# SP feed of the dense blocks and edge attributes rewritten to load ahead, with a shorter loop and three peeled groups

A Trainium2 kernel in raw Bass, reviewed for correctness before it was run.

## The reference

~~~python
import numpy as np
import jax
import jax.numpy as jnp
def _softmax(x, axis=-1):
    return jax.nn.softmax(x, axis=axis)
def _gelu(x):
    return jax.nn.gelu(x, approximate=True)
def _silu(x):
    return jax.nn.silu(x)
def _sigmoid(x):
    return jax.nn.sigmoid(x)
def _layernorm(x, axis=-1, eps=1e-05):
    m = jnp.mean(x, axis=axis, keepdims=True)
    v = jnp.var(x, axis=axis, keepdims=True)
    return (x - m) / jnp.sqrt(v + eps)
def _scatter_add(tgt, idx, src, axis=0):
    return tgt.at[idx].add(src)
def _segment_sum(src, seg, n):
    return jax.ops.segment_sum(src, seg, n)
kernel_name = 'mk_gnn_resnorm_d4_gnn_r64_8df693'
def setup_inputs(seed: int=0):
    np.random.seed(seed)
    _w = jnp.asarray
    def _rec_inputs():
        import jax
        import jax.numpy as jnp
        _gk = jax.random.key(seed)
        x = -0.000202 + 1 * jax.random.normal(jax.random.fold_in(_gk, 1), (100000, 64), jnp.float32)
        src = jax.random.randint(jax.random.fold_in(_gk, 2), (25000,), 0, 100000, jnp.int32)
        dst = jnp.minimum((100000 * jax.random.uniform(jax.random.fold_in(_gk, 3), (25000,)) ** 2.0).astype(jnp.int32), 99999)
        _o = jnp.argsort(dst, stable=True)
        src = src[_o]
        dst = dst[_o]
        edge_attr_16 = 1.36993e-05 + 0.999972 * jax.random.normal(jax.random.fold_in(_gk, 12), (25000, 16), jnp.float32)
        edge_weight = jax.random.uniform(jax.random.fold_in(_gk, 14), (25000,), jnp.float32, 0.0, 0.999999)
        return (x, src, dst, edge_attr_16, edge_weight)
    x, src, dst, edge_attr_16, edge_weight = _rec_inputs()
    def _L0_gnn_setup():
        import jax, jax.numpy as jnp
        import numpy as np
        N = 100000
        E = 20000
        D_IN = 64
        D_OUT = 64
        D_EDGE = 16
        NEG_SLOPE = 0.01
        key = jax.random.key(seed)
        ks = jax.random.split(key, 8)
        x = jax.random.normal(ks[0], (N, D_IN), dtype=jnp.float32)
        edge_attr = jax.random.normal(ks[1], (E, D_EDGE), dtype=jnp.float32)
        src = jax.random.randint(ks[2], (E,), 0, N, dtype=jnp.int32)
        dst = jax.random.randint(ks[3], (E,), 0, N, dtype=jnp.int32)
        W1 = jax.random.normal(ks[4], (D_OUT, D_IN + D_EDGE), dtype=jnp.float32) * (2.0 / (D_OUT + D_IN + D_EDGE)) ** 0.5
        W2 = jax.random.normal(ks[5], (D_OUT, D_IN), dtype=jnp.float32) * (2.0 / (D_OUT + D_IN)) ** 0.5
        attn = jax.random.normal(ks[6], (D_OUT + D_IN,), dtype=jnp.float32) * (2.0 / (1 + D_OUT + D_IN)) ** 0.5
        bias = jnp.zeros((D_OUT,), dtype=jnp.float32)
        return {'x': x, 'edge_attr': edge_attr, 'src': src, 'dst': dst, 'W1': W1, 'W2': W2, 'attn': attn, 'bias': bias}
    _L0_gnn_all = _L0_gnn_setup()
    _L0_gnn_in = {k: v for k, v in _L0_gnn_all.items() if k in ('W1', 'W2', 'attn', 'bias')}
    del _L0_gnn_all
    def _L1_gnn_setup():
        import jax, jax.numpy as jnp
        import numpy as np
        N = 100000
        E = 25000
        D = 64
        LN_EPS = 1e-05
        def _layernorm(h, g, b):
            mu = jnp.mean(h, axis=-1, keepdims=True)
            var = jnp.var(h, axis=-1, keepdims=True)
            return (h - mu) * jax.lax.rsqrt(var + LN_EPS) * g + b
        key = jax.random.key(seed)
        ks = jax.random.split(key, 12)
        s = 1.0 / np.sqrt(D)
        x = jax.random.normal(ks[0], (N, D), dtype=jnp.float32)
        edge_index = jax.random.randint(ks[1], (2, E), 0, N, dtype=jnp.int32)
        routing_factor = jax.random.uniform(ks[2], (E,), dtype=jnp.float32)
        return {'x': x, 'edge_index': edge_index, 'routing_factor': routing_factor, 'W_phys': jax.random.normal(ks[3], (D, D), dtype=jnp.float32) * s, 'W_neur': jax.random.normal(ks[4], (D, D), dtype=jnp.float32) * s, 'att_w': jax.random.normal(ks[5], (2 * D,), dtype=jnp.float32) * s, 'channel_fusion': jnp.float32(0.5), 'mlp_w1': jax.random.normal(ks[6], (2 * D, D), dtype=jnp.float32) * s, 'mlp_b1': jnp.zeros((2 * D,), dtype=jnp.float32), 'mlp_w2': jax.random.normal(ks[7], (D, 2 * D), dtype=jnp.float32) / np.sqrt(2 * D), 'mlp_b2': jnp.zeros((D,), dtype=jnp.float32), 'ln1_g': jnp.ones((D,), dtype=jnp.float32), 'ln1_b': jnp.zeros((D,), dtype=jnp.float32), 'ln2_g': jnp.ones((D,), dtype=jnp.float32), 'ln2_b': jnp.zeros((D,), dtype=jnp.float32)}
    _L1_gnn_all = _L1_gnn_setup()
    _L1_gnn_in = {k: v for k, v in _L1_gnn_all.items() if k in ('W_phys', 'W_neur', 'att_w', 'channel_fusion', 'mlp_w1', 'mlp_b1', 'mlp_w2', 'mlp_b2', 'ln1_g', 'ln1_b', 'ln2_g', 'ln2_b')}
    del _L1_gnn_all
    def _L2_gnn_setup():
        import jax, jax.numpy as jnp
        import numpy as np
        N_NODES = 100000
        IN_FEATS = 64
        OUT_FEATS = 64
        N_EDGES = 18750
        def _symmetric_normalization(edge_index, num_nodes):
            row, col = (edge_index[0], edge_index[1])
            ones = jnp.ones(row.shape[0], dtype=jnp.float32)
            deg = jax.ops.segment_sum(ones, row, num_segments=num_nodes)
            deg_inv_sqrt = jnp.where(deg > 0, jax.lax.rsqrt(jnp.maximum(deg, 1.0)), 0.0)
            return deg_inv_sqrt[row] * deg_inv_sqrt[col]
        key = jax.random.key(seed)
        k1, k2, k3, k4 = jax.random.split(key, 4)
        x = jax.random.normal(k1, (N_NODES, IN_FEATS), dtype=jnp.float32)
        edge_index = jax.random.randint(k2, (2, N_EDGES), 0, N_NODES, dtype=jnp.int64)
        W = jax.random.normal(k3, (OUT_FEATS, IN_FEATS), dtype=jnp.float32) / np.sqrt(IN_FEATS)
        b = jax.random.normal(k4, (OUT_FEATS,), dtype=jnp.float32) * 0.01
        return {'x': x, 'edge_index': edge_index, 'W': W, 'b': b}
    _L2_gnn_all = _L2_gnn_setup()
    _L2_gnn_in = {k: v for k, v in _L2_gnn_all.items() if k in ('W', 'b')}
    del _L2_gnn_all
    def _L3_gnn_setup():
        import jax, jax.numpy as jnp
        import numpy as np
        N = 100000
        NNZ = 25000
        D = 64
        key = jax.random.key(seed)
        k1, k2, k3, k4 = jax.random.split(key, 4)
        x = jax.random.normal(k1, (N, D), dtype=jnp.float32)
        row = jax.random.randint(k2, (NNZ,), 0, N, dtype=jnp.int64)
        col = jax.random.randint(k3, (NNZ,), 0, N, dtype=jnp.int64)
        value = jax.random.uniform(k4, (NNZ,), dtype=jnp.float32)
        return {'x': x, 'row': row, 'col': col, 'value': value, 'size': N}
    _L3_gnn_all = _L3_gnn_setup()
    _L3_gnn_in = {k: v for k, v in _L3_gnn_all.items() if k in ()}
    del _L3_gnn_all
    return {'x': x, 'src': src, 'dst': dst, 'edge_attr_16': edge_attr_16, 'edge_weight': edge_weight, 'L0_gnn_W1': _L0_gnn_in['W1'], 'L0_gnn_W2': _L0_gnn_in['W2'], 'L0_gnn_attn': _L0_gnn_in['attn'], 'L0_gnn_bias': _L0_gnn_in['bias'], 'L1_gnn_W_phys': _L1_gnn_in['W_phys'], 'L1_gnn_W_neur': _L1_gnn_in['W_neur'], 'L1_gnn_att_w': _L1_gnn_in['att_w'], 'L1_gnn_channel_fusion': _L1_gnn_in['channel_fusion'], 'L1_gnn_mlp_w1': _L1_gnn_in['mlp_w1'], 'L1_gnn_mlp_b1': _L1_gnn_in['mlp_b1'], 'L1_gnn_mlp_w2': _L1_gnn_in['mlp_w2'], 'L1_gnn_mlp_b2': _L1_gnn_in['mlp_b2'], 'L1_gnn_ln1_g': _L1_gnn_in['ln1_g'], 'L1_gnn_ln1_b': _L1_gnn_in['ln1_b'], 'L1_gnn_ln2_g': _L1_gnn_in['ln2_g'], 'L1_gnn_ln2_b': _L1_gnn_in['ln2_b'], 'L2_gnn_W': _L2_gnn_in['W'], 'L2_gnn_b': _L2_gnn_in['b']}
def reference(x, src, dst, edge_attr_16, edge_weight, L0_gnn_W1, L0_gnn_W2, L0_gnn_attn, L0_gnn_bias, L1_gnn_W_phys, L1_gnn_W_neur, L1_gnn_att_w, L1_gnn_channel_fusion, L1_gnn_mlp_w1, L1_gnn_mlp_b1, L1_gnn_mlp_w2, L1_gnn_mlp_b2, L1_gnn_ln1_g, L1_gnn_ln1_b, L1_gnn_ln2_g, L1_gnn_ln2_b, L2_gnn_W, L2_gnn_b):
    import jax
    import jax.numpy as jnp
    def _L0_gnn_ref(x, edge_attr, src, dst, W1, W2, attn, bias):
        import jax, jax.numpy as jnp
        import numpy as np
        N = 100000
        E = 20000
        D_IN = 64
        D_OUT = 64
        D_EDGE = 16
        NEG_SLOPE = 0.01
        x_t = x @ W2.T
        x_l = x[src]
        x_r = x[dst]
        f_srt = jnp.concatenate([x_l, edge_attr], axis=-1) @ W1.T
        e = jax.nn.leaky_relu(jnp.concatenate([f_srt, x_r], axis=-1), NEG_SLOPE)
        logits = e @ attn
        seg_max = jax.ops.segment_max(logits, dst, num_segments=N)
        seg_max = jnp.where(jnp.isfinite(seg_max), seg_max, 0.0)
        expd = jnp.exp(logits - seg_max[dst])
        denom = jax.ops.segment_sum(expd, dst, num_segments=N)
        alpha = expd / denom[dst]
        msgs = x_t[src] * alpha[:, None]
        h = jax.ops.segment_sum(msgs, dst, num_segments=N)
        return h + bias
    def _L1_gnn_ref(x, edge_index, routing_factor, W_phys, W_neur, att_w, channel_fusion, mlp_w1, mlp_b1, mlp_w2, mlp_b2, ln1_g, ln1_b, ln2_g, ln2_b):
        import jax, jax.numpy as jnp
        import numpy as np
        N = 100000
        E = 25000
        D = 64
        LN_EPS = 1e-05
        def _layernorm(h, g, b):
            mu = jnp.mean(h, axis=-1, keepdims=True)
            var = jnp.var(h, axis=-1, keepdims=True)
            return (h - mu) * jax.lax.rsqrt(var + LN_EPS) * g + b
        src, dst = (edge_index[0], edge_index[1])
        x_src = x[src]
        att_scores = x_src @ att_w[:D] + x[dst] @ att_w[D:]
        seg_max = jax.ops.segment_max(att_scores, dst, num_segments=N)
        e = jnp.exp(att_scores - seg_max[dst])
        denom = jax.ops.segment_sum(e, dst, num_segments=N)
        att = e / denom[dst]
        phys = routing_factor[:, None] * (x_src @ W_phys.T)
        neur = x_src @ W_neur.T
        alpha = jax.nn.sigmoid(channel_fusion)
        messages = att[:, None] * (alpha * phys + (1.0 - alpha) * neur)
        out = jax.ops.segment_sum(messages, dst, num_segments=N)
        h = _layernorm(jax.nn.gelu(out, approximate=False) + x, ln1_g, ln1_b)
        m = jax.nn.gelu(h @ mlp_w1.T + mlp_b1, approximate=False) @ mlp_w2.T + mlp_b2
        return _layernorm(m + h, ln2_g, ln2_b)
    def _L2_gnn_ref(x, edge_index, W, b):
        import jax, jax.numpy as jnp
        import numpy as np
        N_NODES = 100000
        IN_FEATS = 64
        OUT_FEATS = 64
        N_EDGES = 18750
        def _symmetric_normalization(edge_index, num_nodes):
            row, col = (edge_index[0], edge_index[1])
            ones = jnp.ones(row.shape[0], dtype=jnp.float32)
            deg = jax.ops.segment_sum(ones, row, num_segments=num_nodes)
            deg_inv_sqrt = jnp.where(deg > 0, jax.lax.rsqrt(jnp.maximum(deg, 1.0)), 0.0)
            return deg_inv_sqrt[row] * deg_inv_sqrt[col]
        row, col = (edge_index[0], edge_index[1])
        edge_attr = _symmetric_normalization(edge_index, N_NODES)
        msgs = x[col] * edge_attr[:, None]
        h = jax.ops.segment_sum(msgs, row, num_segments=N_NODES)
        return h @ W.T + b
    def _L3_gnn_ref(x, row, col, value, size):
        import jax, jax.numpy as jnp
        import numpy as np
        N = 100000
        NNZ = 25000
        D = 64
        gathered = value[:, None] * x[col]
        y = jax.ops.segment_sum(gathered, row, num_segments=size)
        return y
    edge_index = jnp.stack([src, dst])
    x = _layernorm(x + _L0_gnn_ref(x, edge_attr_16, src, dst, L0_gnn_W1, L0_gnn_W2, L0_gnn_attn, L0_gnn_bias), axis=-1)
    x = _layernorm(x + _L1_gnn_ref(x, edge_index, edge_weight, L1_gnn_W_phys, L1_gnn_W_neur, L1_gnn_att_w, L1_gnn_channel_fusion, L1_gnn_mlp_w1, L1_gnn_mlp_b1, L1_gnn_mlp_w2, L1_gnn_mlp_b2, L1_gnn_ln1_g, L1_gnn_ln1_b, L1_gnn_ln2_g, L1_gnn_ln2_b), axis=-1)
    x = _layernorm(x + _L2_gnn_ref(x, edge_index, L2_gnn_W, L2_gnn_b), axis=-1)
    x = _layernorm(x + _L3_gnn_ref(x, src, dst, edge_weight, 100000), axis=-1)
    return x
_drawn_inputs = setup_inputs
def setup_inputs(seed=0):
    import zlib
    import numpy as np
    out = dict(_drawn_inputs(seed))
    spreads = {'L0_gnn_bias': (0.0, 0.1),
     'L1_gnn_mlp_b1': (0.0, 0.1),
     'L1_gnn_mlp_b2': (0.0, 0.1),
     'L1_gnn_ln1_g': (1.0, 0.2),
     'L1_gnn_ln1_b': (0.0, 0.1),
     'L1_gnn_ln2_g': (1.0, 0.2),
     'L1_gnn_ln2_b': (0.0, 0.1)}
    factors = {'L1_gnn_att_w': 4.118, 'L2_gnn_b': 4.396}
    for name, (base, spread) in spreads.items():
        noise = np.random.default_rng([zlib.crc32(name.encode()), seed]).standard_normal(out[name].shape)
        drawn = base * np.exp(spread * noise) if base else spread * noise
        out[name] = jnp.asarray(drawn.astype(out[name].dtype))
    for name, factor in factors.items():
        out[name] = (out[name] * factor).astype(out[name].dtype)
    return out
~~~

## The kernel before

This version passed the check below.

Parts that the change does not touch are left out, as marked.

~~~python
import concourse.bass as bass
from concourse import mybir
from contextlib import ExitStack
fp32 = mybir.dt.float32
bf16 = mybir.dt.bfloat16
i32 = mybir.dt.int32
ALU = mybir.AluOpType
ACT = mybir.ActivationFunctionType
AX = mybir.AxisListType
def gnn_resnorm_kernel(nc, x, src, dst, edge_attr, edge_weight, W1, W2, attn, bias0, W_phys, W_neur, att_w,
                       fusion, mlp_w1, mlp_b1, mlp_w2, mlp_b2, ln1_g, ln1_b, ln2_g, ln2_b, L2_W, L2_b, out):
    N, D = x.shape
    E, DE = edge_attr.shape
    HID = mlp_w1.shape[0]
    P = 125
    TC = E // P
    GC = 8
    NGR = TC // GC
    Q = GC // 2
    EW = Q * P
    NB = 1024
    NBLK = -(-N // NB)
    R = 16
    NT = 128 * R
    NTILE = -(-N // NT)
    K = 2
    HB = 782
    HH = HB // 2
    EPS = 1e-5
    NEG = -1e30
    SKIP = 1 << 22
    agg0 = nc.dram_tensor("agg0", (N, D), fp32).ap()
    x2tab = nc.dram_tensor("x2tab", (N, D), fp32).ap()
    acc2 = nc.dram_tensor("acc2", (N, K * D), fp32).ap()
    acc3 = nc.dram_tensor("acc3", (N, K * D), fp32).ap()
    distab = nc.dram_tensor("distab", (128 * HB,), fp32).ap()
# ... lines 37 to 39 left out
    with ctx:
        def sb(name, shape, dt=fp32):
            return ctx.enter_context(nc.sbuf_tensor(name, shape, dt))
# ... lines 43 to 49 left out
        rows = sb("rows", [D, P + 1])
        ends = sb("ends", [P, 4])
        row_flags = sb("row_flags", [D, 4, P])
        ident, blk_j, blk_c, low = (sb(n, [128, 128]) for n in ("ident", "blk_j", "blk_c", "low"))
# ... lines 54 to 61 left out
        LANES = range(2)
# ... lines 63 to 72 left out
        ps = ctx.enter_context(nc.psum_tensor("ps", [128, 8 * 512], fp32))
# ... lines 74 to 88 left out
        w_e = in_ag(Q * 128).rearrange("p (w c) -> p w c", w=Q)
        w1e_s, w1e_t, w1d, w2s = in_ag(DE), in_ag(D), in_ag(128), in_ag(HID)
        g_d = [in_ag(GC * D) for _ in LANES]
        ea_s = [in_ag(GC * DE) for _ in LANES]
        iota_lo, iota_hi = in_ag(128), in_ag(HB)
        oh_lo = [in_ag(64).bitcast(bf16) for _ in LANES]
# ... lines 95 to 109 left out
        LOADED = 16 * (2 * 7 + 2 + 2 * 5 + 2 * 5 + 3 + 3 + 4)
        names = {}
        def S(name):
            if name not in names:
                names[name] = ctx.enter_context(nc.semaphore(name))
# ... lines 115 to 117 left out
        def grp(a, g):
            return a[:, bass.ds(g * GC, GC)]
        def xg(g):
            return xdt[:, bass.ds(g * EW, EW)]
        def xsg(g):
            return xsf[0:P, bass.ds(g * (GC * D), GC * D)]
        def bc(a, d):
            return a.unsqueeze(2).broadcast_to((a.shape[0], a.shape[1], d))
        def t3(a, c=GC):
            return a.rearrange("p (c d) -> p c d", c=c)
        block = ctx.enter_context(nc.Block())
        def groups(eng, body):
            with eng.Fori(0, NGR // 2) as i:
                body(0, i, 2 * i)
                body(1, i, 2 * i + 1)
            body(0, NGR // 2, NGR - 1)
        def group_pairs(eng, steps):
            with eng.Fori(0, NGR // 2) as i:
                both(steps(eng, 0, i, 2 * i), steps(eng, 1, i, 2 * i + 1))
            both(steps(eng, 0, NGR // 2, NGR - 1))
        def of_parity(par):
            return (NGR + 1 - par) // 2
        def both(*programs):
            at = [next(p) for p in programs]
            while any(a is not None for a in at):
                j = min((j for j in range(len(at)) if at[j] is not None), key=lambda j: at[j])
                at[j] = next(programs[j], None)
        assert NBLK == 2 * (2 * NGR - 1)
        def turn(loop, g):
            return loop * (NGR - 1) + g
        def row(loop, g, l):
            if loop == 1 and isinstance(g, int) and l == 1:
                return N - NB
            return (2 * turn(loop, g) + l) * NB
        def groups_and_blocks(eng, loop, edges, dense):
            def body(par, i, g):
                if loop == 0 and isinstance(g, int):
                    both(edges(eng, par, i, g))
                else:
                    both(*(dense(eng, l, turn(loop, g)) for l in LANES), edges(eng, par, i, g))
            groups(eng, body)
        def mlp_pe(pe, h, l, n, c, w, w4, pl, bg):
            yield h + 1
# ... lines 161 to 187 left out
        def mlp_act(act, h, l, n, c, w, pl, bg, stored=None):
            yield h + 2
            act.wait_ge(S(f"mlp_m1{l}"), n + 1)
            if stored is not None:
                act.wait_ge(S(f"blk_st{l}"), stored)
            nc.scalar.activation(b_gl[l][:, :].rearrange("p (b f) -> p b f", b=2)[:, :, 0:w],
# ... lines 194 to 269 left out
        g_x = [b_gl[l][:, 512:1024] for l in LANES]
        def dense_load(sp, l, n, row):
            sp.wait_ge(S(f"blk_t1{l}"), n)
            sp.dma_start(xin[l][:, :], x[bass.ds(row, NB), :].rearrange("(p t) d -> p (t d)", p=128)).then_inc(
                S(f"blk_in{l}"), 16)
        def dense_store(sp, l, n, row):
            sp.wait_ge(S(f"blk_xo{l}"), n + 1)
            sp.dma_start(x2tab[bass.ds(row, NB), :].rearrange("(p t) d -> p (t d)", p=128), g_x[l]).then_inc(
                S(f"blk_st{l}"), 16)
        def end_phase(eng, k):
            eng.drain().then_inc(S("phase"), 1)
            eng.wait_ge(S("phase"), 3 * k)
        def scores0_pe(pe, par, i, g):
            yield 0
            pe.wait_ge(S(f"gathered{par}"), 16 * 2 * GC * (i + 1))
            pe.wait_ge(S(f"ea_in{par}"), 16 * (i + 1))
            pe.wait_ge(S("scores_out"), g)
            for q in range(Q):
# ... lines 288 to 291 left out
            pe.wait_ge(S("s0_xs"), g + 1)
            nc.tensor.transpose(psE[0][:, 0:P], ea_s[par][0:P, :], ident[0:P, 0:P]).then_inc(S("s0_ea_ps"), 1)
            yield 6
            pe.wait_ge(S("s0_xd"), g + 1)
# ... lines 296 to 318 left out
        def scores0_dve(dve, par, i, g):
            yield 2
            dve.wait_ge(S("s0_t"), g + 1)
            nc.vector.tensor_copy(xg(g), psE[1][:, 0:EW]).then_inc(S("s0_xd"), 1)
            nc.vector.tensor_copy(xsg(g), g_s[par][0:P, :]).then_inc(S(f"rows0_used{par}"), 1)
            nc.vector.tensor_copy(ix_a[par][:, :], grp(src_i, g + 2))
            nc.vector.tensor_copy(ix_b[par][:, :], grp(dst_i, g + 2)).then_inc(S(f"idx{par}"), 1)
# ... lines 326 to 335 left out
        def carries_pe(pe, k, n):
            pe.wait_ge(S("seg_ends"), k)
            nc.tensor.transpose(psA[0][0:n, 0:P], edge_col[:, 0:n], ident[0:P, 0:P]).then_inc(S("seg_rows_ps"), 1)
            pe.wait_ge(S("seg_rows"), k)
            src_rows = rows[0:n, 0:P] if k % 2 == 1 else rows[0:n, 1:P + 1]
            nc.tensor.transpose(psB[0][0:P, 0:n], src_rows, ident[0:n, 0:n]).then_inc(S("seg_carry_ps"), 1)
        def carries_dve(dve, k, n, flags, start, op0, op1):
            dve.wait_ge(S("seg_rows_ps"), k)
            if k % 2 == 1:
                nc.vector.memset(rows[0:n, 0:1], start)
                o, a, b = rows[0:n, 1:P + 1], row_flags[0:n, flags, :], psA[0][0:n, 0:P]
            else:
                nc.vector.memset(rows[0:n, P:P + 1], start)
                o, a, b = rows[0:n, 0:P][:, ::-1], row_flags[0:n, flags, ::-1], psA[0][0:n, 0:P][:, ::-1]
# ... lines 350 to 353 left out
        def softmax_dve(dve, m, step):
# ... lines 355 to 359 left out
            def scan(o, a, b, init, op0, op1, back):
                f = (lambda v: v[:, ::-1]) if back else (lambda v: v)
                own(nc.vector.tensor_tensor_scan(f(o), f(a), f(b), init, op0, op1))
            scan(sm1[:, :], pen_f[:, :], score[:, :], NEG, ALU.add, ALU.max, False)
# ... lines 364 to 386 left out
        def sums_dve(dve, m, step):
# ... lines 388 to 394 left out
            def scan_all(flags, back):
# ... lines 396 to 400 left out
                else:
                    U = 8
                    with dve.Fori(0, D // U) as i:
                        for u in range(U):
                            scan(ag[0:P, bass.ds(i * U + u, 1), :].rearrange("p o t -> p (o t)"), flags[:, :])
                own(dve.drain())
            def add_carry(run):
                U = 8
                with dve.Fori(0, D // U) as i:
                    for u in range(U):
                        a = ag[0:P, bass.ds(i * U + u, 1), :].rearrange("p o t -> p (o t)")
                        nc.vector.scalar_tensor_tensor(a, run[:, :], carry[:, bass.ds(i * U + u, 1)], a, ALU.mult, ALU.add)
                own(dve.drain())
            run_f, run_b = score, sm2
# ... lines 415 to 441 left out
        ATL = (3, 4, 5, 6)
        def dst1_pe(pe, par, i, g):
            yield 2
            pe.wait_ge(S("ln_rows_e"), g + 1)
            pe.wait_ge(S("scores_out"), NGR + g)
            for q in range(Q):
                last_t = nc.tensor.transpose(psE[0][:, P * q:P * q + P], g_s[par][0:P, 128 * q:128 * q + 128], ident[0:P, 0:P])
# ... lines 449 to 464 left out
        def dst1_dve(dve, par, i, g):
            yield 0
            dve.wait_ge(S(f"agg0_sent{par}"), 16 * GC * i)
            dve.wait_ge(S("ln_t_e"), g)
            nc.vector.tensor_copy(t3(g_s[par][0:P, :]), ag[0:P, :, bass.ds(g * GC, GC)].rearrange("p d t -> p t d")).then_inc(
                S("ln_rows_e"), 1)
            nc.vector.tensor_copy(ix_a[par][:, :], grp(last_i, g)).then_inc(S("d1_idx"), 1)
# ... lines 472 to 476 left out
            yield 18
            dve.wait_ge(S("scores_ps"), NGR + g + 1)
            nc.vector.tensor_copy(grp(score, g), psE[0][0:P, 0:GC]).then_inc(S("scores_out"), 1)
        NDENSE = 2 * NGR - 1
        def lane_count(l, loop, i):
            return 4 * NDENSE + {3: i, 4: of_parity(l) + 3 * i, 5: 4 * of_parity(l) + i}[loop]
        def src1_pe(pe, l, i, g):
            A, B, G, H = psL[l]
# ... lines 485 to 501 left out
        def src1_act(act, l, i, g):
            A, B, G, H = psL[l]
# ... lines 504 to 508 left out
        def src1_dve(dve, l, i, g):
            A, B, G, H = psL[l]
# ... lines 511 to 547 left out
        def dst2_pe(pe, l, i, g):
            A, B, G, H = psL[l]
# ... lines 550 to 566 left out
        def dst2_act(act, l, i, g):
            A, B, G, H = psL[l]
# ... lines 569 to 583 left out
        def dst2_dve(dve, l, i, g):
            A, B, G, H = psL[l]
            n, c = of_parity(l) + i, lane_count(l, 4, i)
            yield 0
            dve.wait_ge(S(f"ln_t{l}"), n)
            nc.vector.tensor_copy(t3(g_s[l][0:P, :]), ag[0:P, :, bass.ds(g * GC, GC)].rearrange("p d t -> p t d")).then_inc(
                S(f"ln_rows{l}"), 1)
            dve.wait_ge(S(f"e2_idx{l}"), 4 * i)
# ... lines 592 to 625 left out
        def dst3_pe(pe, l, i, g):
            A, B, G, H = psL[l]
# ... lines 628 to 642 left out
        def dst3_act(act, l, i, g):
            A, B, G, H = psL[l]
# ... lines 645 to 649 left out
        def dst3_dve(dve, l, i, g):
            A, B, G, H = psL[l]
# ... lines 652 to 655 left out
            nc.vector.tensor_tensor(t3(b_gl[l][0:P, 0:512]), a[:, :, 0, :], a[:, :, 1, :], ALU.add).then_inc(S(f"part{l}"), 1)
            nc.vector.tensor_copy(ix_a[l][:, :], grp(dst_i, g + 2)).then_inc(S(f"idx{l}"), 1)
            nc.vector.tensor_copy(sf[l][:, :], grp(src_i, g)).then_inc(S(f"msg_sf{l}"), 1)
            dve.wait_ge(S(f"part{l}"), of_parity(l) + i + 1)
            nc.vector.tensor_tensor(t3(xin[l][0:P, :]), t3(b_gl[l][0:P, 0:512]), bc(grp(dis, g), D), ALU.mult).then_inc(
                S(f"ln_rows{l}"), 1)
            yield 7
            dve.wait_ge(S(f"rstds{l}"), c + 1)
            nc.vector.scalar_tensor_tensor(b_h[l][:, 0:EW], B[:, 0:EW], col(C2), b_s[l][:, 0:EW], ALU.add,
                                           ALU.mult).then_inc(S(f"ln_x{l}"), 1)
            yield 9
            dve.wait_ge(S(f"rows_ps{l}"), n + 1)
            nc.vector.tensor_tensor(t3(zs[l][0:P, :]), t3(A[0:P, :]), bc(grp(ew, g), D), ALU.mult).then_inc(S(f"msg_zs{l}"), 1)
            same_dve(dve, l, m)
            yield 11
            dve.wait_ge(S(f"msg_z_ps{l}"), m + 1)
            for c in range(K):
                dve.wait_ge(S(f"added{c}{l}"), 16 * (GC // K) * m)
            nc.vector.tensor_copy(ix_b[l][:, :], grp(acc_i, g))
            nc.vector.tensor_copy(zrow[l][0:P, :], B[0:P, :]).then_inc(S(f"msg_zrow{l}"), 1)
        at_[0] = 0
        l_x2 = [in_ag(R * D) for _ in LANES]
        l_a2 = [in_ag(R * K * D) for _ in LANES]
        l_a3 = [in_ag(R * K * D) for _ in LANES]
        xt_[0] = 0
        l_dis = [in_xsn(R) for _ in LANES]
        l_s2 = [in_xsn(R * D) for _ in LANES]
        l_s3 = [in_xsn(R * D) for _ in LANES]
        l_out = [in_xsn(R * D) for _ in LANES]
        l_u = in_xsn(R * D)
        l_st = in_xsn(R * 6)
        l_m, l_d, l_v, l_rs = (in_xsn(R) for _ in range(4))
        def tiles(eng, body):
            with eng.Fori(0, NTILE // 2) as i:
                body(eng, 0, i, 2 * i, 2 * i * NT)
                body(eng, 1, i, 2 * i + 1, (2 * i + 1) * NT)
            body(eng, 0, NTILE // 2, NTILE - 1, N - NT)
        def t3r(a):
            return a.rearrange("p (r d) -> p r d", r=R)
        def last_load(sp, par, i, n, row):
            sp.wait_ge(S(f"l_used{par}"), i)
            for t, a in ((x2tab, l_x2), (acc2, l_a2), (acc3, l_a3)):
                sp.dma_start(a[par], t[bass.ds(row, NT), :].rearrange("(p r) d -> p (r d)", p=128)).then_inc(S(f"l_in{par}"), 16)
            sp.dma_start(l_dis[par], distab[bass.ds(row, NT)].rearrange("(p r) -> p r", p=128)).then_inc(S(f"l_in{par}"), 16)
        def last_pool(pool, par, i, n, row):
            pool.wait_ge(S(f"l_in{par}"), 64 * (i + 1))
            pool.wait_ge(S(f"l_used{par}"), i)
            pool.sem_inc(S("pool_turn"))
            a2 = l_a2[par].rearrange("p (r k d) -> p r k d", r=R, k=K)
            a3 = l_a3[par].rearrange("p (r k d) -> p r k d", r=R, k=K)
            nc.gpsimd.tensor_tensor(t3r(l_s2[par]), a2[:, :, 0, :], a2[:, :, 1, :], ALU.add).then_inc(S(f"l_sums{par}"), 1)
            nc.gpsimd.tensor_tensor(t3r(l_s3[par]), a3[:, :, 0, :], a3[:, :, 1, :], ALU.add).then_inc(S(f"l_sums{par}"), 1)
        def last_act(act, par, i, n, row):
            for m in range(2):
                act.wait_ge(S("l_var"), 2 * n + m + 1)
                nc.scalar.activation(l_rs, l_v, ACT.Abs_reciprocal_sqrt, bias=col(EPSV)).then_inc(S("l_rstd"), 1)
        def last_dve(dve, par, i, n, row):
            C = 13
            k = [0]
            def own(ins):
                k[0] += 1
                ins.then_inc(S("l_step"), 1)
                dve.wait_ge(S("l_step"), C * n + k[0])
            def norm(m, o):
                for r in range(R):
                    st = nc.vector.bn_stats(l_st[:, 6 * r:6 * r + 6], l_u[:, D * r:D * r + D])
                own(st)
                s = l_st.rearrange("p (r c) -> p r c", c=6)
                me, ve, mo, vo = s[:, :, 1], s[:, :, 2], s[:, :, 4], s[:, :, 5]
                nc.vector.tensor_tensor(l_d, me, mo, ALU.subtract)
                nc.vector.tensor_tensor(l_m, me, mo, ALU.add)
                own(nc.vector.tensor_tensor(l_v, ve, vo, ALU.add))
                own(nc.vector.tensor_tensor(l_d, l_d, l_d, ALU.mult))
                own(nc.vector.tensor_scalar(l_d, l_d, 0.25, None, ALU.mult))
                nc.vector.scalar_tensor_tensor(l_v, l_v, 1.0 / D, l_d, ALU.mult, ALU.add).then_inc(S("l_var"), 1)
                own(nc.vector.tensor_scalar(l_m, l_m, -0.5, None, ALU.mult))
                dve.wait_ge(S("l_rstd"), 2 * n + m + 1)
                for r in range(R):
                    ap = nc.vector.tensor_scalar(o[:, D * r:D * r + D], l_u[:, D * r:D * r + D], l_m[:, r:r + 1],
                                                 l_rs[:, r:r + 1], ALU.add, ALU.mult)
                return ap
            dve.wait_ge(S(f"l_sums{par}"), 2 * (i + 1))
            own(nc.vector.tensor_tensor(t3r(l_u), t3r(l_s2[par]), bc(l_dis[par], D), ALU.mult))
            own(nc.vector.tensor_tensor(l_u, l_u, l_x2[par], ALU.add))
            own(norm(0, l_u))
            nc.vector.tensor_tensor(l_u, l_u, l_s3[par], ALU.add).then_inc(S(f"l_used{par}"), 1)
            dve.wait_ge(S(f"l_used{par}"), i + 1)
            dve.wait_ge(S(f"l_out{par}"), 16 * i)
            norm(1, l_out[par]).then_inc(S("l_done"), 1)
            dve.wait_ge(S("l_done"), n + 1)
            assert k[0] == C
        def last_store(sp, par, i, n, row):
            sp.wait_ge(S("l_done"), n + 1)
            if isinstance(n, int) and n == NTILE - 1:
                for l in LANES:
                    sp.wait_ge(S(f"l_out{l}"), 16 * (NTILE // 2))
            sp.dma_start(out[bass.ds(row, NT), :].rearrange("(p r) d -> p (r d)", p=128), l_out[par]).then_inc(
                S(f"l_out{par}"), 16)
        VECS = ((B0, bias0), (G1, ln1_g), (LB1, ln1_b), (G2, ln2_g), (LB2, ln2_b), (MB2, mlp_b2), (L2B, L2_b))
        MATS = ((0, W2), (1, W1[:, 0:D]), (2, W_phys), (3, W_neur), (4, L2_W))
        @block.sync
        def _(sp):
            sp.wait_ge(S("cleared"), 1)
            n = 0
            def get(o, a):
                nonlocal n
                sp.dma_start(o, a).then_inc(S("loaded"), 16)
                n += 16
            for v, a in VECS:
                for h in range(2):
                    get(vec[64 * h:64 * h + 64, v:v + 1], a.rearrange("(d o) -> d o", o=1))
            get(col(MB1), mlp_b1.rearrange("(d o) -> d o", o=1))
            get(col(FUS), fusion.rearrange("(a o) -> a o", o=1).broadcast_to((128, 1)))
            for m, a in MATS:
                for h in range(2):
                    get(wbd[64 * h:64 * h + 64, m, 64 * h:64 * h + 64], a)
            for h in range(2):
                get(w1d[:, 64 * h:64 * h + 64], mlp_w1)
                for m, a in ((0, attn[0:D]), (1, attn[D:2 * D]), (2, att_w[0:D]), (3, att_w[D:2 * D])):
                    get(att[64 * h:64 * h + 64, m, h:h + 1], a.rearrange("(d o) -> d o", o=1))
            get(w2s[0:D, :], mlp_w2)
            get(w1e_s[0:D, :], W1[:, D:D + DE])
            get(b2_row[:, :], L2_b.rearrange("(o d) -> o d", o=1).broadcast_to((128, D)))
            get(src_i[:, 0:TC], src.rearrange("(p t) -> p t", p=P))
            get(dst_i[:, 0:TC], dst.rearrange("(p t) -> p t", p=P))
            get(ew[:, :], edge_weight.rearrange("(p t) -> p t", p=P))
            prev_i, next_i = prev_f.bitcast(i32), next_f.bitcast(i32)
            get(prev_i[1:P, :], dst[TC - 1:E - 1].rearrange("(p t) -> p t", t=TC))
            get(prev_i[0:1, 1:TC], dst[0:TC - 1].rearrange("(o t) -> o t", o=1))
            get(next_i[0:P - 1, :], dst[1:E - TC + 1].rearrange("(p t) -> p t", t=TC))
            get(next_i[P - 1:P, 0:TC - 1], dst[E - TC + 1:E].rearrange("(o t) -> o t", o=1))
            assert n == LOADED
            def fill(table, part, parts, s):
                v = table.rearrange("n d -> (n d)").rearrange("(p r f) -> p r f", p=128, f=zero.shape[1])
                n = v.shape[1] // parts
                sp.dma_start(v[:, bass.ds(part * n, n), :], zero[:, :].unsqueeze(1).broadcast_to((128, n, v.shape[2]))).then_inc(
                    S(s), 16)
            fill(agg0, 0, 1, "zeroed0")
            sp.wait_ge(S("w1e_t"), 1)
            for c in range(GC):
                sp.dma_start(w_e[DE * c:DE * c + DE, c // 2, 64 * (c % 2):64 * (c % 2) + 64], w1e_t[0:DE, :]).then_inc(
                    S("w_e_in"), 16)
            sp.wait_ge(S("dis_made"), 1)
            sp.dma_start(distab.rearrange("(p h) -> p h", p=128), deg).then_inc(S("dis_out"), 16)
            eav = edge_attr.rearrange("(p t) d -> p (t d)", p=P)
            def feed(loop, par, i, g):
                if loop == 0:
                    if not isinstance(g, int):
                        for l in LANES:
                            dense_load(sp, l, turn(0, g), row(0, g, l))
                    sp.wait_ge(S(f"rows0_used{par}"), i)
                    sp.dma_start(ea_s[par][0:P, :], eav[:, bass.ds(g * (GC * DE), GC * DE)]).then_inc(S(f"ea_in{par}"), 16)
                    if not isinstance(g, int):
                        for l in LANES:
                            dense_store(sp, l, turn(0, g), row(0, g, l))
                else:
                    for l in LANES:
                        dense_load(sp, l, turn(1, g), row(1, g, l))
                    for l in LANES:
                        if l == 1 and isinstance(g, int):
                            sp.wait_ge(S("blk_st0"), 16 * NDENSE)
                            sp.wait_ge(S("blk_st1"), 16 * (NDENSE - 1))
                        dense_store(sp, l, turn(1, g), row(1, g, l))
                fill((acc2, acc3)[loop], g, NGR, f"zeroed{2 + loop}")
            for loop in range(2):
                groups(sp, lambda par, i, g, loop=loop: feed(loop, par, i, g))
            for c in range(K):
                for par in LANES:
                    sp.wait_ge(S(f"added{c}{par}"), 2 * 16 * (GC // K) * of_parity(par))
            last_load(sp, 0, 0, 0, 0)
            last_load(sp, 1, 0, 1, NT)
            with sp.Fori(0, NTILE // 2 - 1) as i:
                for par in LANES:
                    last_store(sp, par, i, 2 * i + par, (2 * i + par) * NT)
                    last_load(sp, par, i + 1, 2 * i + 2 + par, (2 * i + 2 + par) * NT)
            i = NTILE // 2 - 1
            last_store(sp, 0, i, 2 * i, 2 * i * NT)
            last_load(sp, 0, i + 1, NTILE - 1, N - NT)
            last_store(sp, 1, i, 2 * i + 1, (2 * i + 1) * NT)
            last_store(sp, 0, i + 1, NTILE - 1, N - NT)
            sp.wait_ge(S("l_out0"), 16 * (NTILE // 2 + 1))
            sp.wait_ge(S("l_out1"), 16 * (NTILE // 2))
        @block.gpsimd
        def _(pool):
            nc.gpsimd.memset(ident[:, :], 1.0).then_inc(S("pool_c"), 1)
            nc.gpsimd.memset(low[:, :], 1.0).then_inc(S("pool_c"), 1)
            pool.wait_ge(S("pool_c"), 2)
            nc.gpsimd.affine_select(out=ident[:, :], in_=ident[:, :], pattern=[[-1, 128]], compare_op=ALU.is_equal, fill=0.0,
                                    base=0, channel_multiplier=1).then_inc(S("pool_c"), 1)
            nc.gpsimd.affine_select(out=low[:, :], in_=low[:, :], pattern=[[-1, 128]], compare_op=ALU.is_gt, fill=0.0,
                                    base=0, channel_multiplier=1).then_inc(S("pool_c"), 1)
            nc.gpsimd.iota(iota_lo, pattern=[[1, 128]], base=0, channel_multiplier=0,
                           allow_small_or_imprecise_dtypes=True).then_inc(S("pool_c"), 1)
            nc.gpsimd.iota(iota_hi, pattern=[[1, HB]], base=0, channel_multiplier=0,
                           allow_small_or_imprecise_dtypes=True).then_inc(S("pool_c"), 1)
            nc.gpsimd.iota(chain_of[:, :], pattern=[[0, GC // K], [1, K]], base=0, channel_multiplier=0,
                           allow_small_or_imprecise_dtypes=True).then_inc(S("pool_c"), 1)
            def at(ap):
                return bass.IndirectOffsetOnAxis(ap=ap, axis=0)
            def gather(o, table, ix, s):
                pool.indirect_dma_start(out=o, out_offset=None, in_=table, in_offset=at(ix)).then_inc(s, 16)
            def scatter(table, rows_n, ix, a, s, add=False):
                kw = dict(compute_op=ALU.add) if add else {}
                pool.indirect_dma_start(out=table, out_offset=at(ix), in_=a, in_offset=None, bounds_check=rows_n - 1,
                                        oob_is_err=False, **kw).then_inc(s, 16)
            def cols(a, k, w=D):
                return a[0:P, w * k:w * k + w]
            def g0(par, i, g):
                pool.wait_ge(S(f"idx{par}"), i + 1)
                pool.wait_ge(S(f"rows0_used{par}"), i)
                pool.sem_inc(S("pool_turn"))
                for k in range(GC):
                    gather(cols(g_s[par], k), x, ix_a[par][:, k:k + 1], S(f"gathered{par}"))
                    gather(cols(g_d[par], k), x, ix_b[par][:, k:k + 1], S(f"gathered{par}"))
            groups(pool, g0)
            pool.wait_ge(S("dis_out"), 16)
            pool.wait_ge(S("w_made"), 1)
            for t in range(TC):
                gather(dis[:, t:t + 1], distab.rearrange("(n o) -> n o", o=1), dst_i[:, t:t + 1], S("dis_in"))
            def s1(par, i, g):
                pool.wait_ge(S("d1_idx"), g + 1)
                pool.sem_inc(S("pool_turn"))
                for k in range(GC):
                    scatter(agg0, N, ix_a[par][:, k:k + 1], cols(g_s[par], k), S(f"agg0_sent{par}"))
            pool.wait_ge(S("zeroed0"), 16)
            groups(pool, s1)
            for par in LANES:
                pool.wait_ge(S(f"agg0_sent{par}"), 16 * GC * of_parity(par))
            def g3(par, i, g):
                pool.wait_ge(S(f"idx{par}"), of_parity(par) + 1 + i + 1)
                pool.sem_inc(S("pool_turn"))
                for k in range(GC):
                    gather(cols(g_s[par], k), agg0, ix_b[par][:, k:k + 1], S(f"gathered{par}"))
            groups(pool, g3)
            for l in LANES:
                pool.wait_ge(S(f"blk_st{l}"), 16 * NDENSE)
            pool.wait_ge(S("zeroed2"), 16 * NGR)
            def chain_wait(layer, c, par, i, k):
                if k >= K:
                    pool.wait_ge(S(f"added{c}{par}"), 16 * ((GC // K) * (layer * of_parity(par) + i) + k // K))
                elif par == 0:
                    pool.wait_ge(S(f"added{c}1"), 16 * (GC // K) * (layer * of_parity(1) + i))
                else:
                    pool.wait_ge(S(f"added{c}0"), 16 * (GC // K) * (layer * of_parity(0) + i + 1))
                pool.sem_inc(S("pool_turn"))
            def s2(par, i, g):
                pool.wait_ge(S(f"e2_xrow{par}"), i + 1)
                pool.sem_inc(S("pool_turn"))
                for k in range(GC // 2):
                    scatter(x2tab, N, ix_a[par][:, k:k + 1], cols(xrow[par], k), S(f"x2_sent{par}"))
                pool.wait_ge(S(f"msg_zrow{par}"), i + 1)
                for k in range(GC):
                    chain_wait(0, k % K, par, i, k)
                    scatter(acc2_rows, N * K, ix_b[par][:, k:k + 1], cols(zrow[par], k), S(f"added{k % K}{par}"), add=True)
                    if k % 2:
                        j = GC // 2 + k // 2
                        scatter(x2tab, N, ix_a[par][:, j:j + 1], cols(xrow[par], j), S(f"x2_sent{par}"))
            groups(pool, s2)
            for c in range(K):
                for par in LANES:
                    pool.wait_ge(S(f"added{c}{par}"), 16 * (GC // K) * of_parity(par))
            for par in LANES:
                pool.wait_ge(S(f"x2_sent{par}"), 16 * GC * of_parity(par))
            pool.wait_ge(S("zeroed3"), 16 * NGR)
            def g6(par, i, g):
                pool.wait_ge(S(f"idx{par}"), 2 * (of_parity(par) + 1) + i + 1)
                pool.sem_inc(S("pool_turn"))
                for k in range(GC):
                    gather(cols(g_a[par], k, K * D), acc2, ix_a[par][:, k:k + 1], S(f"gathered{par}"))
            def s3(par, i, g):
                pool.wait_ge(S(f"msg_zrow{par}"), of_parity(par) + i + 1)
                for k in range(GC):
                    chain_wait(1, k % K, par, i, k)
                    scatter(acc3_rows, N * K, ix_b[par][:, k:k + 1], cols(zrow[par], k), S(f"added{k % K}{par}"), add=True)
            g6(0, 0, 0)
            with pool.Fori(0, NGR // 2) as i:
                g6(1, i, 2 * i + 1)
                s3(0, i, 2 * i)
                g6(0, i + 1, 2 * i + 2)
                s3(1, i, 2 * i + 1)
            s3(0, NGR // 2, NGR - 1)
            tiles(pool, last_pool)
        @block.tensor
        def _(pe):
            pe.wait_ge(S("pool_c"), 7)
            pe.wait_ge(S("consts"), 1)
            z = oh_hi[0][0:P, 0:HH]
            pe.wait_ge(S("hist_ready"), 1)
            for h in range(2):
                last_h = nc.tensor.matmul(psGH[0][:, 512 * h:512 * h + HH], oh_lo[0][0:P, :], z, start=True, stop=False)
            last_h.then_inc(S("hist_pe"), 1)
            with pe.Fori(0, TC // 2) as i:
                for l in LANES:
                    pe.wait_ge(S(f"onehot{l}"), i + 1)
                    for h in range(2):
                        last_h = nc.tensor.matmul(psGH[0][:, 512 * h:512 * h + HH], oh_lo[l][0:P, :],
                                                  oh_hi[l][0:P, HH * h:HH * h + HH], start=False, stop=False)
                    last_h.then_inc(S(f"onehot_used{l}"), 1)
            pe.wait_ge(S("hist_ready"), 2)
            for h in range(2):
                last_h = nc.tensor.matmul(psGH[0][:, 512 * h:512 * h + HH], oh_lo[0][0:P, :], z, start=False, stop=True)
            last_h.then_inc(S("hist_pe"), 1)
            pe.wait_ge(S("loaded"), LOADED)
            nc.tensor.matmul(psA[0][:, 0:128], wbd[:, 0, :], blk_c[:, :], start=True, stop=True)
            for m in range(1, 4):
                nc.tensor.matmul(psA[0][:, 128 * m:128 * m + 128], wbd[:, m, :], ident[:, :], start=True, stop=True)
            nc.tensor.matmul(psB[0][:, 0:128], wbd[:, 4, :], ident[:, :], start=True, stop=True)
            nc.tensor.transpose(psB[0][:, 128:256], w1d, ident[:, :])
            nc.tensor.matmul(psB[0][:, 256:320], w2s[0:D, :], blk_c[0:D, 0:D], start=True, stop=True)
            nc.tensor.transpose(psB[0][0:DE, 384:384 + D], w1e_s[0:D, :], ident[0:D, 0:D]).then_inc(S("setup_ps"), 1)
            pe.wait_ge(S("w_made"), 1)
            for j, v in enumerate((B0, CR, LB2, L2B)):
                nc.tensor.matmul(psA[1][:, j:j + 1], blk_c[:, :], col(v), start=True, stop=True)
            nc.tensor.matmul(psA[1][:, 4:5], wt[0:D, W1T, :], vec[0:D, LB1:LB1 + 1], start=True, stop=True)
            for f in range(4):
                last_f = nc.tensor.matmul(psB[1][0:D, P * f:P * f + P], ends[:, f:f + 1].broadcast_to((P, D)),
                                          ident[0:P, 0:P], start=True, stop=True)
            last_f.then_inc(S("setup_ps"), 1)
# ... lines 974 to 1011 left out
        def _(dve):
# ... lines 1013 to 1048 left out
            dve.wait_ge(S("hist_pe"), 1)
            with dve.Fori(0, TC // 2) as i:
                for l in LANES:
                    dve.wait_ge(S(f"onehot_used{l}"), i)
                    nc.vector.tensor_scalar(oh_lo[l][0:P, :], iota_lo[0:P, :], src_lo[0:P, bass.ds(2 * i + l, 1)], None,
                                            ALU.is_equal)
                    nc.vector.tensor_scalar(oh_hi[l][0:P, :], iota_hi[0:P, :], src_hi[0:P, bass.ds(2 * i + l, 1)], None,
                                            ALU.is_equal).then_inc(S(f"onehot{l}"), 1)
            dve.wait_ge(S("onehot_used0"), TC // 2)
# ... lines 1058 to 1063 left out
            dve.wait_ge(S("setup_ps"), 1)
            nc.vector.tensor_copy(w1e_t[0:DE, :], psB[0][0:DE, 384:384 + D]).then_inc(S("w1e_t"), 1)
            dve.wait_ge(S("fusion"), 1)
            own(nc.vector.tensor_scalar(col(T0), col(FUN), -1.0, 1.0, ALU.mult, ALU.add))
# ... lines 1068 to 1085 left out
            for f, a in enumerate((same, nxt, pen_f, pen_b)):
                nc.vector.tensor_reduce(ends[:, f:f + 1], a[:, :], AX.X, ALU.min)
            for l in LANES:
                nc.vector.tensor_copy(ix_a[l][:, :], src_i[:, GC * l:GC * l + GC])
# ... lines 1090 to 1127 left out
_INS = ['x', 'src', 'dst', 'edge_attr_16', 'edge_weight', 'L0_gnn_W1', 'L0_gnn_W2', 'L0_gnn_attn', 'L0_gnn_bias',
# ... lines 1129 to 1131 left out
def kernel(**inputs):
    import numpy as _np
    import concourse.bacc as _bacc
    from concourse import mybir as _mybir
    from concourse.bass_utils import run_bass_kernel_spmd as _run
    nc = _bacc.Bacc("TRN2", target_bir_lowering=False, num_devices=1)
    arrays, args = {}, []
    for name in _INS:
# ... lines 1140 to 1143 left out
        args.append(nc.dram_tensor(f"in_{name}_dram", a.shape, _mybir.dt.from_np(a.dtype), kind="ExternalInput").ap())
    shape = inputs["x"].shape
    args.append(nc.dram_tensor("out_0_dram", shape, _mybir.dt.float32, kind="ExternalOutput").ap())
# ... lines 1147 to 1150 left out
~~~

## The change

The SP queue used to load a dense block, wait for its result, store it, and only then load the next one. The new feed issues the load of turn n+1 before the store of turn n, and fetches the edge attributes two groups ahead, so that the loads hide behind the compute of the current turn. The first loads move in front of the loops. Each loop runs 11 dynamic trips of two groups and then three groups with constant indices, so that the prefetch can stop at the end and cross from loop 0 into loop 1.

~~~diff
--- before.py
+++ after.py
@@ -797,29 +797,37 @@
                     S("w_e_in"), 16)
             sp.wait_ge(S("dis_made"), 1)
             sp.dma_start(distab.rearrange("(p h) -> p h", p=128), deg).then_inc(S("dis_out"), 16)
             eav = edge_attr.rearrange("(p t) d -> p (t d)", p=P)
+            def edge_load(par, i, g):
+                sp.dma_start(ea_s[par][0:P, :], eav[:, bass.ds(g * (GC * DE), GC * DE)]).then_inc(S(f"ea_in{par}"), 16)
             def feed(loop, par, i, g):
-                if loop == 0:
-                    if not isinstance(g, int):
-                        for l in LANES:
-                            dense_load(sp, l, turn(0, g), row(0, g, l))
-                    sp.wait_ge(S(f"rows0_used{par}"), i)
-                    sp.dma_start(ea_s[par][0:P, :], eav[:, bass.ds(g * (GC * DE), GC * DE)]).then_inc(S(f"ea_in{par}"), 16)
-                    if not isinstance(g, int):
-                        for l in LANES:
-                            dense_store(sp, l, turn(0, g), row(0, g, l))
-                else:
+                peeled = isinstance(g, int)
+                n = turn(loop, g)
+                ends = (loop == 0 and peeled and g == NGR - 1, loop == 1 and peeled and g == NGR - 1)
+                if not (ends[0] or ends[1]):
                     for l in LANES:
-                        dense_load(sp, l, turn(1, g), row(1, g, l))
+                        dense_load(sp, l, n + 1, row(loop, g + 1, l))
+                if not ends[0]:
                     for l in LANES:
-                        if l == 1 and isinstance(g, int):
+                        if ends[1] and l == 1:
                             sp.wait_ge(S("blk_st0"), 16 * NDENSE)
                             sp.wait_ge(S("blk_st1"), 16 * (NDENSE - 1))
-                        dense_store(sp, l, turn(1, g), row(1, g, l))
+                        dense_store(sp, l, n, row(loop, g, l))
                 fill((acc2, acc3)[loop], g, NGR, f"zeroed{2 + loop}")
+                if loop == 0 and not (peeled and g + 2 >= NGR):
+                    sp.wait_ge(S(f"rows0_used{par}"), i + 1)
+                    edge_load(par, i + 1, g + 2)
+            edge_load(0, 0, 0)
+            edge_load(1, 0, 1)
+            for l in LANES:
+                dense_load(sp, l, 0, l * NB)
             for loop in range(2):
-                groups(sp, lambda par, i, g, loop=loop: feed(loop, par, i, g))
+                with sp.Fori(0, NGR // 2 - 1) as i:
+                    for par in LANES:
+                        feed(loop, par, i, 2 * i + par)
+                for g in range(NGR - 3, NGR):
+                    feed(loop, g % 2, g // 2, g)
             for c in range(K):
                 for par in LANES:
                     sp.wait_ge(S(f"added{c}{par}"), 2 * 16 * (GC // K) * of_parity(par))
             last_load(sp, 0, 0, 0, 0)
~~~

## The check

The check is the build for the chip, then a run in the instruction-level simulator with its race detector on. The run must end, and the outputs must be finite and agree with the reference within bounds. The ways it can end:

A. it passes
B. a data race: two accesses to the same memory (SBUF, PSUM or DRAM) that nothing orders, a PSUM bank conflict among them
C. a semaphore race: a wait that different increments can meet, or an increment or clear that is not ordered with a wait and can change what the wait sees
D. deadlock or hang: instructions wait on each other for ever, whether the build finds the cycle, the simulator stops, or the run times out
E. NaN or inf turns up in an output or on the way
F. wrong values: finite, but they differ from the reference by more than the check allows
G. a read of memory that was never written or still holds another tile's data, or an access out of bounds
H. the build refuses the kernel: no space, an operand or instruction that the hardware rules do not allow, or a check of the builder such as low-precision accumulation
I. the chip stops the program with an error

## The review, before the run

Sizes: TC = 200, NGR = 25, NB = 1024, NDENSE = 49. `turn(0, g)` covers 0..23 and `turn(1, g)` covers 24..48.

**Row addresses (least trusted).** `row` was not changed. It contains `if loop == 1 and isinstance(g, int) and l == 1: return N - NB`. The test for a Python integer stood for "the last group", because `groups` passes an integer only for `NGR - 1`.

The new feed runs `sp.Fori(0, NGR // 2 - 1)`, which covers g = 0..21, and then `for g in range(NGR - 3, NGR)`. So g = 22, 23 and 24 are all integers. In loop 1, lane 1:

- Turn 46 (g = 22) is loaded from the dynamic part at g = 21, at the right row 93·1024 = 95232. It is stored at `row(1, 22, 1)` = N − NB = 98976.
- Turn 47 (g = 23) is loaded by `row(loop, g + 1, l)` with g = 22, hence from 98976 instead of 97280. It is stored at 98976 too.
- Turn 48 (g = 24) is loaded from and stored to 98976, which is correct.

Rows 95232..96255 and 97280..98303 of `x2tab` therefore get no dense store. `x2tab` is an internal DRAM tensor that nothing zeroes; `fill` covers only agg0, acc2 and acc3.

The only other writer is the scatter in `s2`, which reaches nodes with an incoming edge. With dst = 100000·u², each of these two blocks holds about 130 of the 25000 edges. Roughly 900 of each block's 1024 rows stay unwritten.

`last_load` reads every row of `x2tab`. Then `nc.vector.tensor_tensor(l_u, l_u, l_x2[par], ALU.add)` feeds them to the norms and the output. Tiles 46 (94208..96255), 47 (96256..98303) and 48 (97952..99999) are hit. The unwritten rows of `x2tab` read as NaN in the simulator, so these rows come out NaN. If DRAM held zeros they would be finite and wrong.

**Stores that now overlap.** The three lane 1 stores at 98976 and the lane 0 store of turn 48 (98304..99327) share bytes. The Trainium skill's page "DMA: Bandwidth & Descriptors" says that issuing two DMAs on one queue does not order their writes.

- Lane 1 with itself: `act.wait_ge(S(f"blk_st{l}"), stored)` must protect the reuse of `b_gl`. That puts store n before result n+1, and so before store n+1.
- Final lane 1 store: the waits on `blk_st0` ≥ 16·49 and `blk_st1` ≥ 16·48 are kept.
- Lane 1 turn 47 against lane 0 turn 48: no direct wait. An order probably follows through ACT, which waits for lane 1's store before lane 0's later norm steps. Some race chance remains.

**xin.** Load n+1 waits `blk_t1{l}` ≥ n+1, so turn n's transposes have read the buffer. Only one load per lane is in flight, so `blk_in` stays unambiguous. A later reader of xin in the same turn would be exposed, but the wait's name and value suggest that the transposes are the last readers.

**ea_s.** Groups 0 and 1 are loaded first, then g+2 for g = 0..22, which makes 25 loads with the right parity counts. Each load of g+2 waits `rows0_used{par}` ≥ i+1. It also follows the store of turn g, whose late PE steps come after the edge-attribute transpose of group g.

**Deadlock.** Load n+1 needs only turn n's transposes, and load n was issued before. Group g's edge data is issued two groups earlier. Loop 0, g = 23 loads turn 24 from row 48·1024, which is right, and g = 24 only fills. No cycle was found.

**Counts.** Each lane has 49 loads and 49 stores, so Pool's `blk_st{l}` ≥ 16·NDENSE is met. Both fills run 25 times. The local `ends` shadows an SBUF tensor only inside `feed`. All row ranges stay inside N.

Chances: A 2%, B 8%, C 2%, D 3%, E 64%, F 11%, G 8%, H 1%, I 1%.

Forecast: E.

## The result

The version produced NaN or inf.

~~~text
NonfiniteError: x2tab has 59008 nan elements, 45.01953125%
~~~

## The repair

A later version passed the same check. Against the failing version:

~~~diff
--- before.py
+++ after.py
@@ -140,19 +140,19 @@
         def both(*programs):
             at = [next(p) for p in programs]
             while any(a is not None for a in at):
                 j = min((j for j in range(len(at)) if at[j] is not None), key=lambda j: at[j])
                 at[j] = next(programs[j], None)
         assert NBLK == 2 * (2 * NGR - 1)
         def turn(loop, g):
             return loop * (NGR - 1) + g
         def row(loop, g, l):
-            if loop == 1 and isinstance(g, int) and l == 1:
+            if loop == 1 and isinstance(g, int) and g == NGR - 1 and l == 1:
                 return N - NB
             return (2 * turn(loop, g) + l) * NB
         def groups_and_blocks(eng, loop, edges, dense):
             def body(par, i, g):
                 if loop == 0 and isinstance(g, int):
                     both(edges(eng, par, i, g))
                 else:
                     both(*(dense(eng, l, turn(loop, g)) for l in LANES), edges(eng, par, i, g))
             groups(eng, body)
~~~

## Why

The fault sits between two places. `row`, which the change left alone, tests `if loop == 1 and isinstance(g, int) and l == 1:` and returns `N - NB`. The new loops call it with more than one integer `g`.

Before the change, `groups` passed a Python integer only in `body(0, NGR // 2, NGR - 1)`, so "is an integer" meant g = 24. The new feed ends each loop with `for g in range(NGR - 3, NGR)`, so g = 22, 23 and 24 are all integers. In loop 1, lane 1, the addresses become:

- Turn 46 (g = 22): loaded by the dynamic trip at g = 21 from (2·46 + 1)·1024 = 95232, then stored at `row(1, 22, 1)` = 100000 − 1024 = 98976.
- Turn 47 (g = 23): loaded from 98976 and stored at 98976. The right place is 95·1024 = 97280.
- Turn 48 (g = 24): loaded from and stored at 98976, which is correct, because 97·1024 + 1024 exceeds N.

Rows 95232..96255 and 97280..98303 of `x2tab` therefore get no dense store. In the code printed, the only other writer of `x2tab` is the scatter in `s2`, which by the index it carries reaches only some rows. No `fill` covers `x2tab`.

The message fits this. 59008 / 0.4501953125 = 131072 = 2048 · 64, which is one `last_load` tile of NT rows. 59008 / 64 = 922 whole rows. Tile 46 (94208..96255) holds one whole lost block, and so does tile 47 (96256..98303). A block has 1024 rows, so 102 of them were written by the scatter. Tile 48 starts at 97952 and holds only 352 rows of the lost range, so it cannot give 922.

About 130 edges are expected in such a block, landing on about 122 distinct nodes. The count of 102 is somewhat low but plausible.

The repair is one line: `if loop == 1 and isinstance(g, int) and g == NGR - 1 and l == 1:`. Now `row(1, 22, 1)` is 95232 and `row(1, 23, 1)` is 97280. Only g = 24 is clamped to 98976. The loads and stores of these turns both go through `row`, so both are corrected, and every row of `x2tab` has a dense store again. This cures the fault; it does not silence the check.

It also removes the repeated lane 1 stores to 98976. The overlap of the last two blocks, 98976..99327, remains and was there before the change.

The prefetch order, the early edge loads, the peeled trips, the `fill` calls and the semaphore waits are untouched by the repair. The repaired version passed with all of them, so none of them makes the run fail once the test in `row` is right; the peeled trips did harm only together with the old test.

The message does not name the tile. SP issues the load of tile 46 before that of tile 47, so tile 46 is likely but not proven. Nor does the run show what the output would have held had it gone on.

## On a chip

Yes. By the code, about nine tenths of the rows in two 1024-row blocks of `x2tab` would hold whatever that DRAM held before, and `last_load` and `last_dve` would carry it into `out`, as wrong or non-finite rows unless those bytes happened to be right, with nothing in the code printed to notice. This rests on the code alone; no run on a chip is shown.

## The review in hindsight

The review was right, in cause and in letter. The deciding step was to take the unchanged helper `row` and ask what its test now means: "The test for a Python integer stood for "the last group", because `groups` passes an integer only for `NGR - 1`." It then put g = 22, 23 and 24 through the helper and found the two blocks with no dense store.

Its estimate of "Roughly 900" unwritten rows per block agrees with the 922 that the message works out to. Separating the load address from the store address also paid off: turn 46 is loaded from the right row and only its store goes astray, which a check of the loads alone would have shown as one lost block instead of two.

One small difference: the review followed the NaN through `l_u` to the output rows, while the tool already reported it on `x2tab`, over one tile's worth of elements.

## What to carry to other kernels

When a loop's peeled part grows from one trip to several, search every helper for tests such as `isinstance(g, int)` that stood for "the last trip", including helpers the change does not touch. Tabulate the load and store addresses of the peeled trips separately and check that together the stores cover the whole table. When a tool gives a count and a percentage, divide them: the quotient gives the number of elements the percentage refers to, here one tile load and not the whole table, and the row count can then narrow down which blocks were missed.
